# A change to a kernel

A Trainium2 kernel in Tile for eight cores. Each change is traced through the code before it is run; then its result is given, and at the end why.

## The inputs

From the reference program:

~~~python
kernel_name = 'mk_hybrid_d1_jaxref_r8_c45269'
~~~

The reference program's inputs, by name, type and shape, before any split over the cores:

~~~text
L0_attn_a_x: bfloat16 [4, 512, 128]
L0_attn_a_W: bfloat16 [400, 128]
L0_attn_b_Wi: bfloat16 [128, 128]
L0_attn_b_Wf: bfloat16 [128, 128]
L0_attn_b_Wg: bfloat16 [128, 128]
L0_attn_b_conv_i: bfloat16 [128, 4]
L0_attn_b_conv_f: bfloat16 [128, 4]
L0_attn_b_g_norm_weight: bfloat16 [128]
L0_attn_b_Wo: bfloat16 [128, 128]
L0_ffn_gate_w: bfloat16 [8, 128]
L0_ffn_expert_bias: bfloat16 [8]
L0_ffn_w1: bfloat16 [8, 128, 352]
L0_ffn_w2: bfloat16 [8, 352, 128]
L0_ffn_w3: bfloat16 [8, 128, 352]
~~~

## The kernel

This version passes the check below. Lines that stand in the diff are not repeated here, as marked.

~~~python
import numpy as np
import ml_dtypes
from contextlib import ExitStack
import concourse.bass as bass
import concourse.tile as tile
from concourse import mybir
BF, F16, F32 = mybir.dt.bfloat16, mybir.dt.float16, mybir.dt.float32
U32 = mybir.dt.uint32
A = mybir.AluOpType
AF = mybir.ActivationFunctionType
AX = mybir.AxisListType
PSUM = bass.MemoryType.PSUM
GROUP = [list(range(8))]
EPS = 1e-7
LN_EPS = 1e-5
def input_shard_spec():
    return {"L0_attn_a_x": (("core_a", "core_b"), None, None)}
def _consts():
    i = np.arange(128)
    u, s = i[:, None], i[None, :]
    ident = np.eye(128)
# ... lines 22 to 28 stand in the diff
        u = np.arange(128)[:, None]
        tok = 2 * np.arange(64)[None, :] + p
        pref = (u <= tok).astype(float)
# ... lines 32 to 46 stand in the diff
    g = {k[3:]: v for k, v in ins.items()}
    x_d, out = g["attn_a_x"], outs[0]
    V, S, G, T = nc.vector, nc.scalar, nc.gpsimd, nc.tensor
    cst_d = nc.inline_tensor(_consts(), name="cst_tab")
    par_d = nc.inline_tensor(_parity(), name="par_tab")
    mb_d = nc.inline_tensor(_maskbits(), name="mb_tab")
    pid = nc.partition_id()
    par_i = pid % 2
    with ExitStack() as ctx:
        cp = ctx.enter_context(tc.tile_pool(name="cp", bufs=1))
        us = ctx.enter_context(tc.tile_pool(name="us", bufs=2))
# ... lines 58 to 81 stand in the diff
        nc.sync.dma_start(out=ebias[:], in_=g["ffn_expert_bias"].rearrange("(o e) -> o e", o=1).broadcast_to([128, 8]))
        w1t = sb([128, 8, 384], BF, "w1t")
        w3t = sb([128, 8, 384], BF, "w3t")
# ... lines 85 to 93 stand in the diff
            nc.sync.dma_start(out=hw[nm][:], in_=g["attn_b_" + nm][:, :])
        cb = {}
        for nm in ["conv_f", "conv_i"]:
            cb[nm] = sb([128, 128, 4], BF, "cb" + nm)
# ... lines 98 to 108 stand in the diff
        V.memset(one32[:], 1.0)
        P1 = sb([128, 16, 128], F16, "P1")
        P5 = sb([128, 16, 128], F16, "P5")
        G.memset(P1[:, :, 0:64], 0.0)
        G.memset(P5[:, :, 0:64], 0.0)
        G.memset(w1t[:, :, 352:384], 0.0)
        G.memset(w3t[:, :, 352:384], 0.0)
# ... lines 116 to 123 stand in the diff
        T.transpose(wps[:, 384:400], wg_n[:], ident[0:16, 0:16])
        T.transpose(wps[:, 400:408], gw_n[:], ident[0:8, 0:8])
        WT = sb([128, 408], BF, "WT")
        S.copy(out=WT[:], in_=wps[:, 0:408])
# ... lines 128 to 182 stand in the diff
        for k in range(4):
            o = vg[k // 2][:, k % 2, 0:144]
# ... lines 185 to 232 stand in the diff
        O = {}
# ... lines 234 to 252 stand in the diff
            for h in range(8 * h2, 8 * h2 + 8):
                o = O[ci // 2][:, ci % 2, h * 9:h * 9 + 9]
                T.matmul(o, Pt[ci][:, h, :], Vh[:, kb, h, :], start=True, stop=False)
                T.matmul(o, Pt[ci][:, h, :], Vl[:, kb, h, :], start=False, stop=True)
        x1 = [sb([128, 128], F32, "x1_%d" % t) for t in range(2)]
        def combine(t):
            ow = []
            for i in ([0] if t == 0 else [1, 2]):
                o_ = sb([128, 2, 16, 9], F32, "Os%d" % i)
                V.tensor_tensor(out=o_[:].rearrange("p a h d -> p (a h) d"), in0=O[i][:].rearrange("p a (h d) -> p (a h) d", d=9),
                                in1=e2[:, 2 * i:2 * i + 2, :].rearrange("p a h -> p (a h)").unsqueeze(2).broadcast_to([128, 32, 9]), op=A.mult)
                ow.append(o_)
            if t == 1:
# ... lines 266 to 271 stand in the diff
            V.tensor_tensor(out=y[:], in0=o_[:, 0, :, 0:8], in1=rn[:].unsqueeze(2).broadcast_to([128, 16, 8]), op=A.mult)
            V.tensor_tensor(out=x1[t][:], in0=y[:].rearrange("p h d -> p (h d)"), in1=xo[:, t, :], op=A.add)
        ebf = sb([128, 8], F32, "ebf")
        id32 = sb([128, 128], F32, "id32")
        id16 = sb([128, 128], F16, "id16")
        G.tensor_copy(out=ebf[:], in_=ebias[:])
        G.tensor_copy(out=id32[:], in_=ident)
        G.tensor_copy(out=id16[:], in_=ident)
        def rstd(x, nm):
            s6 = sb([128, 6], F32, nm + "s6")
            m2 = sb([128, 2], F32, nm + "m2")
            ve = sb([128, 1], F32, nm + "ve")
            r = sb([128, 1], F32, nm + "r")
            V.bn_stats(out=s6[:], in_=x)
            V.bn_aggr(out=m2[:], in_=s6[:])
# ... lines 287 to 384 stand in the diff
            taps = [[(3, E_(0)), (2, O_(1)), (1, E_(1)), (0, O_(2))], [(3, O_(0)), (2, E_(0)), (1, O_(1)), (0, E_(1))]]
            pr = psO(nm + "pr", (128, 2, 2, 128))
            for w_, wn in enumerate(("Wf", "Wi")):
                for q in range(2):
                    for n_, (k, rhs) in enumerate(taps[q]):
                        T.matmul(pr[:, w_, q, :], cw[wn][:, k, :], rhs, start=(n_ == 0), stop=(n_ == 3))
            Th = sb([128, 256], F32, nm + "Th")
            Fg = sb([128, 256], F32, nm + "Fg")
            si = sb([128, 256], F32, nm + "si")
# ... lines 394 to 459 stand in the diff
~~~

## The check

Each version is built for the chip and then run in the instruction-level simulator with its race detector on. The run must end, and the outputs must be finite and agree with the reference within bounds. A version can fail by a data race, a semaphore race, a deadlock, NaN or inf, wrong values, a read of memory that it has not written, or a refusal by the build. The simulator fills memory that was never written with NaN and refuses most reads of bytes that still belong to an earlier tile. Tile gives a tile its slot at its first write; tiles of one tag take their slots in the order in which the code first writes them, while other ready work may be reordered; a deadlock over slots is found when the kernel is built. The race detector takes semaphore waits and drains, with what follows from them, as order. Queue order serves between TensorE's matmuls and transposes, except in the row-tile case below; on another engine it does not order a compute instruction's write after an earlier compute instruction's read, whatever the distance. It also counts as data races, when nothing orders them, two engines on one PSUM bank and 32-partition quadrant, reads included; two matmuls from different row tiles of one tiling mode into one bank and quadrant; and two Pool instructions in which different Q7 cores both read or both write the same 16 partitions, the cores being counted from each operand's start partition. A wait on an engine's compute instruction covers its earlier compute instructions. Most reads of SBUF or PSUM bytes last written under another tensor's name are refused, padding included.

## Change 1, to the kernel above

~~~diff
--- before.py
+++ after.py
@@ -22,7 +22,7 @@
     cen = np.eye(128) - 1.0 / 128
     m1 = ((u > 63) & (u <= s)).astype(float) - ((u <= 63) & (u > s)).astype(float)
     h = np.repeat((i > 63).astype(float)[:, None], 128, 1)
-    return np.concatenate([ident, cen, m1, h, np.ones((128, 128))], 1).astype(ml_dtypes.bfloat16)
+    return np.concatenate([ident, cen, -m1, h, np.ones((128, 128))], 1).astype(ml_dtypes.bfloat16)
 def _parity():
     out = []
     for p in range(2):
@@ -32,15 +32,17 @@
         m1 = ((u > 63) & (u <= tok)).astype(float) - ((u <= 63) & (u > tok)).astype(float)
         h = np.repeat((u > 63).astype(float), 64, 1)
         one, z = np.ones((128, 64)), np.zeros((128, 64))
-        own = (u == tok).astype(float)
-        mq = np.stack([((np.arange(128) // 8) % 4 == j).astype(float) for j in range(4)], 1)
-        out.append(np.concatenate([m1, h, z, m1, pref, one, z, pref, own, mq], 1))
+        out.append(np.concatenate([m1, h, z, m1, pref, one, z, pref], 1))
     return np.stack(out, 1).astype(ml_dtypes.bfloat16)
 def _maskbits():
     u = np.arange(128)[:, None]
-    out = np.full((128, 2, 128), 0x7FFFFFFF, np.uint32)
+    out = np.full((128, 2, 196), 0x7FFFFFFF, np.uint32)
     for p in range(2):
-        out[:, p, 0:64] = np.where(u <= 2 * np.arange(64)[None, :] + p, 0x7FFFFFFF, 0)
+        tok = 2 * np.arange(64)[None, :] + p
+        out[:, p, 0:64] = np.where(u <= tok, 0x7FFFFFFF, 0)
+        out[:, p, 128:192] = (u == tok).astype(np.float32).view(np.uint32)
+        for j in range(4):
+            out[:, p, 192 + j] = ((np.arange(128) // 8) % 4 == j).astype(np.float32).view(np.uint32)
     return out
 def kernel(tc, ins, outs):
     nc = tc.nc
@@ -58,24 +60,25 @@
         fh = ctx.enter_context(tc.tile_pool(name="fh", bufs=3))
         ps = ctx.enter_context(tc.tile_pool(name="ps", bufs=1, space=PSUM))
         sb = lambda shape, dt, name: cp.tile(shape, dt, name=name)
-        psS = lambda name: ps.tile([128, 2, 512], F32, name=name, tag="S", bufs=2)
+        psS = lambda name: ps.tile([128, 512], F32, name=name, tag="S", bufs=4)
         psM = lambda name, shape=(128, 512), dt=F32: ps.tile(list(shape), dt, name=name, tag="M", bufs=1)
         psO = lambda name, shape=(128, 512), dt=F32: ps.tile(list(shape), dt, name=name, tag="O", bufs=3)
         cst = sb([128, 640], BF, "cst")
-        S.dma_start(out=cst[:], in_=cst_d[:])
-        xn = sb([128, 4, 128], BF, "xn")
-        nc.sync.dma_start(out=xn[:], in_=x_d[0].rearrange("(k p) c -> p k c", p=128))
+        S.dma_start(out=cst[:, 0:256], in_=cst_d[:, 0:256])
         w_n = sb([128, 3, 128], BF, "w_n")
         W_d = g["attn_a_W"]
         nc.sync.dma_start(out=w_n[:], in_=W_d[0:384, :].rearrange("(k p) c -> p k c", p=128))
+        xn = sb([128, 4, 128], BF, "xn")
+        nc.sync.dma_start(out=xn[:], in_=x_d[0].rearrange("(k p) c -> p k c", p=128))
         wg_n = sb([16, 128], BF, "wg_n")
         nc.sync.dma_start(out=wg_n[:], in_=W_d[384:400, :])
         gw_n = sb([8, 128], BF, "gw_n")
-        S.dma_start(out=gw_n[:], in_=g["ffn_gate_w"][:, :])
-        par2 = sb([128, 2, 580], BF, "par2")
+        nc.sync.dma_start(out=gw_n[:], in_=g["ffn_gate_w"][:, :])
+        mb2 = sb([128, 2, 196], U32, "mb2")
+        nc.sync.dma_start(out=mb2[:], in_=mb_d[:])
+        nc.sync.dma_start(out=cst[:, 256:640], in_=cst_d[:, 256:640])
+        par2 = sb([128, 2, 512], BF, "par2")
         nc.sync.dma_start(out=par2[:], in_=par_d[:])
-        mb2 = sb([128, 2, 128], U32, "mb2")
-        nc.sync.dma_start(out=mb2[:], in_=mb_d[:])
         xo = sb([128, 2, 128], BF, "xo")
         nc.sync.dma_start(out=xo[:], in_=x_d[0].rearrange("(t i q) c -> q i t c", t=2, q=2)[bass.ds(par_i, 1)].rearrange("o i t c -> (o i) t c"))
         ebias = sb([128, 8], BF, "ebias")
@@ -85,9 +88,6 @@
         w2t = sb([128, 8, 3, 128], BF, "w2t")
         nc.sync.dma_start(out=w1t[:, :, 0:352], in_=g["ffn_w1"].rearrange("e d f -> d e f"))
         nc.sync.dma_start(out=w3t[:, :, 0:352], in_=g["ffn_w3"].rearrange("e d f -> d e f"))
-        for c in range(3):
-            n = 128 if c < 2 else 96
-            nc.sync.dma_start(out=w2t[0:n, :, c, :], in_=g["ffn_w2"][:, c * 128:c * 128 + n, :].rearrange("e f d -> f e d"))
         hw = {}
         for nm in ["Wf", "Wi", "Wg", "Wo"]:
             hw[nm] = sb([128, 128], BF, "h" + nm)
@@ -98,11 +98,17 @@
             nc.sync.dma_start(out=cb[nm][:], in_=g["attn_b_" + nm].rearrange("(o d) k -> o d k", o=1).broadcast_to([128, 128, 4]))
         gnw = sb([128, 1], BF, "gnw")
         nc.sync.dma_start(out=gnw[:], in_=g["attn_b_g_norm_weight"].rearrange("(d o) -> d o", o=1))
-        ident, CEN, M1, HH, ONE = (cst[:, 128 * k:128 * k + 128] for k in range(5))
+        for c in range(3):
+            n = 128 if c < 2 else 96
+            nc.sync.dma_start(out=w2t[0:n, :, c, :], in_=g["ffn_w2"][:, c * 128:c * 128 + n, :].rearrange("e f d -> f e d"))
+        ident, CEN, M1N, HH, ONE = (cst[:, 128 * k:128 * k + 128] for k in range(5))
+        S.preload_act_table_set("natural_log_exp_and_others")
         one_col = sb([128, 1], F32, "one_col")
         eps_ln = sb([128, 1], F32, "eps_ln")
         mhalf = sb([128, 1], F32, "mhalf")
         one32 = sb([128, 128], F32, "one32")
+        junk = sb([128, 512], BF, "junk")
+        G.memset(junk[:], 0.0)
         V.memset(one_col[:], 1.0)
         V.memset(eps_ln[:], LN_EPS)
         V.memset(mhalf[:], -0.5)
@@ -116,8 +122,13 @@
         G.memset(w2t[96:128, :, 2, :], 0.0)
         EO = sb([128, 2, 258], F16, "EO")
         G.memset(EO[:, :, 0:2], 0.0)
+        def warm(n, cols=512):
+            w_ = psS("warm")
+            for _ in range(n):
+                T.matmul(w_[:, 0:cols], junk[:, 0:128], junk[:, 0:cols], start=True, stop=True)
         def vabs(o, i):
             V.tensor_scalar(out=o.bitcast(U32), in0=i.bitcast(U32), scalar1=0x7FFFFFFF, scalar2=None, op0=A.bitwise_and)
+        warm(8)
         wps = psM("wps", (128, 512), BF)
         for k in range(3):
             T.transpose(wps[:, k * 128:(k + 1) * 128], w_n[:, k, :], ident)
@@ -128,55 +139,58 @@
         xps = psO("xps", (128, 512), BF)
         for k in range(4):
             T.transpose(xps[:, k * 128:(k + 1) * 128], xn[:, k, :], ident)
-        xT = sb([128, 512], BF, "xT")
-        V.tensor_copy(out=xT[:], in_=xps[:])
         st = sb([128, 4, 6], F32, "st")
         mv = sb([128, 4, 2], F32, "mv")
         rs = sb([128, 4], F32, "rs")
         for k in range(4):
             V.bn_stats(out=st[:, k, :], in_=xn[:, k, :])
+        xT = sb([128, 512], BF, "xT")
+        V.tensor_copy(out=xT[:], in_=xps[:])
         for k in range(4):
             V.bn_aggr(out=mv[:, k, :], in_=st[:, k, :])
-        S.activation(out=rs[:], in_=mv[:, :, 1], func=AF.Ln, bias=eps_ln[:])
-        S.activation(out=rs[:], in_=rs[:], func=AF.Exp, scale=-0.5)
         wc = psS("wc")
-        T.matmul(wc[:, 0, 0:408], CEN, WT[:], start=True, stop=True)
+        T.matmul(wc[:, 0:408], CEN, WT[:], start=True, stop=True)
         Wh = sb([128, 400], BF, "Wh")
         Wl = sb([128, 400], BF, "Wl")
         gwT = sb([128, 8], F32, "gwT")
-        S.copy(out=Wh[:], in_=wc[:, 0, 0:400])
-        V.tensor_tensor(out=Wl[:], in0=wc[:, 0, 0:400], in1=Wh[:], op=A.subtract)
-        V.tensor_copy(out=gwT[:], in_=wc[:, 0, 400:408])
-        prs = sb([128, 580], BF, "prs")
+        S.copy(out=Wh[:], in_=wc[:, 0:400])
+        V.tensor_tensor(out=Wl[:], in0=wc[:, 0:400], in1=Wh[:], op=A.subtract)
+        S.activation(out=rs[:], in_=mv[:, :, 1], func=AF.Ln, bias=eps_ln[:])
+        S.activation(out=rs[:], in_=rs[:], func=AF.Exp, scale=-0.5)
+        tab = sb([128, 196], U32, "tab")
+        V.tensor_scalar(out=tab[:], in0=mb2[:, bass.ds(par_i, 1), :].rearrange("p o f -> p (o f)"), scalar1=0x7FFFFFFF,
+                        scalar2=None, op0=A.bitwise_and)
+        mA = tab[:, 0:128]
+        own = tab[:, 128:192].bitcast(F32)
+        mq = tab[:, 192:196].bitcast(F32)
+        prs = sb([128, 512], BF, "prs")
         G.tensor_copy(out=prs[:], in_=par2[:, bass.ds(par_i, 1), :].rearrange("p o f -> p (o f)"))
         DA, DB, PA, PB = (prs[:, 128 * k:128 * k + 128] for k in range(4))
-        mq = sb([128, 4], F32, "mq")
-        own = sb([128, 64], F32, "own")
-        V.tensor_copy(out=own[:], in_=prs[:, 512:576])
-        V.tensor_copy(out=mq[:], in_=prs[:, 576:580])
-        mA = sb([128, 128], U32, "mA")
-        V.tensor_scalar(out=mA[:], in0=mb2[:, bass.ds(par_i, 1), :].rearrange("p o f -> p (o f)"), scalar1=0x7FFFFFFF,
-                        scalar2=None, op0=A.bitwise_and)
-        kq = psS("kq")
-        T.matmul(kq[:, 0, :], Wh[:, 128:256], xT[:], start=True, stop=False)
-        T.matmul(kq[:, 0, :], Wl[:, 128:256], xT[:], start=False, stop=True)
+        kps, qps, rps = psS("kps"), psS("qps"), psM("rps")
         xqT = xT[:].rearrange("c (i q) -> c q i", q=2)[:, bass.ds(par_i, 1), :].rearrange("c o i -> c (o i)")
-        T.matmul(kq[:, 1, 0:256], Wh[:, 0:128], xqT, start=True, stop=False)
-        T.matmul(kq[:, 1, 0:256], Wl[:, 0:128], xqT, start=False, stop=True)
+        T.matmul(kps[:], Wh[:, 128:256], xT[:], start=True, stop=False)
+        T.matmul(qps[:, 0:256], Wh[:, 0:128], xqT, start=True, stop=False)
+        T.matmul(kps[:], Wl[:, 128:256], xT[:], start=False, stop=True)
+        T.matmul(qps[:, 0:256], Wl[:, 0:128], xqT, start=False, stop=True)
         dgr = sb([128, 4, 64], F32, "dgr")
-        V.tensor_tensor(out=dgr[:], in0=own[:].unsqueeze(1).broadcast_to([128, 4, 64]),
+        V.tensor_tensor(out=dgr[:], in0=own.unsqueeze(1).broadcast_to([128, 4, 64]),
                         in1=rs[:].unsqueeze(2).broadcast_to([128, 4, 64]), op=A.mult)
-        T.matmul(kq[:, 1, 256:512], one32[:], dgr[:].rearrange("p a b -> p (a b)"), start=True, stop=True)
+        T.matmul(rps[:, 0:256], one32[:], dgr[:].rearrange("p a b -> p (a b)"), start=True, stop=True)
         KT = sb([128, 512], F16, "KT")
-        S.copy(out=KT[:], in_=kq[:, 0, :])
+        S.copy(out=KT[:], in_=kps[:])
         rr = sb([128, 256], F32, "rr")
-        S.copy(out=rr[:], in_=kq[:, 1, 256:512])
+        S.copy(out=rr[:], in_=rps[:, 0:256])
         QT = sb([128, 4, 256], F16, "QT")
         Qs = sb([128, 256], F16, "Qs")
-        V.tensor_tensor(out=Qs[:], in0=kq[:, 1, 0:256], in1=rr[:], op=A.mult)
+        V.tensor_copy(out=gwT[:], in_=wc[:, 400:408])
+        V.tensor_tensor(out=Qs[:], in0=qps[:, 0:256], in1=rr[:], op=A.mult)
         for j in range(4):
-            (V if j % 2 == 0 else G).tensor_scalar(out=QT[:, j, :], in0=Qs[:], scalar1=mq[:, j:j + 1], scalar2=None, op0=A.mult)
+            V.tensor_scalar(out=QT[:, j, :], in0=Qs[:], scalar1=mq[:, j:j + 1], scalar2=None, op0=A.mult)
         es = sb([128, 4], F32, "es")
+        rs2 = sb([128, 4], F32, "rs2")
+        rs3 = sb([128, 4], F32, "rs3")
+        G.tensor_tensor(out=rs2[:], in0=rs[:], in1=rs[:], op=A.mult)
+        G.tensor_tensor(out=rs3[:], in0=rs2[:], in1=rs[:], op=A.mult)
         V.reciprocal(out=es[:], in_=rs[:])
         V.tensor_scalar(out=es[:], in0=es[:], scalar1=EPS, scalar2=None, op0=A.mult)
         vg = [psO("vg%d" % i, (128, 2, 256)) for i in range(2)]
@@ -185,48 +199,50 @@
             T.matmul(o, xT[:, k * 128:(k + 1) * 128], Wh[:, 256:400], start=True, stop=False)
             T.matmul(o, xT[:, k * 128:(k + 1) * 128], Wl[:, 256:400], start=False, stop=True)
         z = sb([128, 4, 16], F32, "z")
-        for i in range(2):
-            V.tensor_tensor(out=z[:, 2 * i:2 * i + 2], in0=vg[i][:, :, 128:144],
-                            in1=rs[:, 2 * i:2 * i + 2].unsqueeze(2).broadcast_to([128, 2, 16]), op=A.mult)
         az = sb([128, 4, 16], F32, "az")
-        vabs(az[:], z[:])
-        S.activation(out=az[:], in_=az[:], func=AF.Exp, scale=-1.0)
-        S.activation(out=az[:], in_=az[:], func=AF.Ln, bias=one_col[:])
         lg = sb([128, 4, 16], F32, "lg")
         lh = sb([128, 4, 16], BF, "lh")
         ll = sb([128, 4, 16], BF, "ll")
-        V.scalar_tensor_tensor(out=lg[:], in0=z[:], scalar=0.0, in1=az[:], op0=A.min, op1=A.subtract)
-        V.tensor_copy(out=lh[:], in_=lg[:])
-        V.tensor_tensor(out=ll[:], in0=lg[:], in1=lh[:], op=A.subtract)
-        fe = psM("fe")
-        T.matmul(fe[:, 0:64], M1, lh[:].rearrange("p a b -> p (a b)"), start=True, stop=False)
-        T.matmul(fe[:, 0:64], M1, ll[:].rearrange("p a b -> p (a b)"), start=False, stop=True)
-        combos = [[(DA, 0), (PB, 1)], [(DB, 1)],
-                  [(HH, 0), (ONE, 1), (PA, 2), (PB, 3)], [(HH, 1), (PA, 2), (PB, 3)], [(DA, 2), (PB, 3)], [(DB, 3)]]
-        for ci, cl in enumerate(combos):
-            mm = [(m, l[:, k, :]) for (m, k) in cl for l in (lh, ll)]
-            for n_, (m, r) in enumerate(mm):
-                T.matmul(fe[:, 64 + 16 * ci:80 + 16 * ci], m, r, start=(n_ == 0), stop=(n_ == len(mm) - 1))
-        f2 = sb([128, 4, 16], F32, "f2")
-        S.activation(out=f2[:].rearrange("p a b -> p (a b)"), in_=fe[:, 0:64], func=AF.Exp, scale=-1.0)
-        e2 = sb([128, 6, 16], F32, "e2")
-        ec = sb([128, 96], F32, "ec")
-        V.tensor_scalar(out=ec[:], in0=fe[:, 64:160], scalar1=85.0, scalar2=None, op0=A.min)
-        S.activation(out=e2[:].rearrange("p a b -> p (a b)"), in_=ec[:], func=AF.Exp)
+        fx = sb([128, 160], F32, "fx")
+        f2 = fx[:, 0:64].rearrange("p (k h) -> p k h", k=4)
+        e2 = fx[:, 64:160].rearrange("p (c h) -> p c h", c=6)
         Vf = sb([128, 4, 16, 9], F32, "Vf")
         Vh = sb([128, 4, 16, 9], BF, "Vh")
         Vl = sb([128, 4, 16, 9], BF, "Vl")
         f2r = sb([128, 4, 16], F32, "f2r")
-        rsb = rs[:].unsqueeze(2).broadcast_to([128, 4, 16])
-        V.tensor_tensor(out=f2[:], in0=f2[:], in1=rsb, op=A.mult)
-        V.tensor_tensor(out=f2[:], in0=f2[:], in1=rsb, op=A.mult)
-        V.tensor_tensor(out=f2r[:], in0=f2[:], in1=rsb, op=A.mult)
-        G.tensor_copy(out=Vf[:, :, :, 8], in_=f2[:])
-        for k in range(4):
-            V.tensor_tensor(out=Vf[:, k, :, 0:8], in0=vg[k // 2][:, k % 2, 0:128].rearrange("p (h d) -> p h d", d=8),
-                            in1=f2r[:, k, :].unsqueeze(2).broadcast_to([128, 16, 8]), op=A.mult)
-        V.tensor_copy(out=Vh[:], in_=Vf[:])
-        V.tensor_tensor(out=Vl[:], in0=Vf[:], in1=Vh[:], op=A.subtract)
+        def values():
+            for i in range(2):
+                V.tensor_tensor(out=z[:, 2 * i:2 * i + 2], in0=vg[i][:, :, 128:144],
+                                in1=rs[:, 2 * i:2 * i + 2].unsqueeze(2).broadcast_to([128, 2, 16]), op=A.mult)
+            vabs(az[:], z[:])
+            S.activation(out=az[:], in_=az[:], func=AF.Exp, scale=-1.0)
+            S.activation(out=az[:], in_=az[:], func=AF.Ln, bias=one_col[:])
+            yield
+            V.scalar_tensor_tensor(out=lh[:], in0=z[:], scalar=0.0, in1=az[:], op0=A.min, op1=A.subtract)
+            V.scalar_tensor_tensor(out=lg[:], in0=z[:], scalar=0.0, in1=az[:], op0=A.min, op1=A.subtract)
+            V.tensor_tensor(out=ll[:], in0=lg[:], in1=lh[:], op=A.subtract)
+            yield
+            fe = psM("fe")
+            T.matmul(fe[:, 0:64], M1N, lh[:].rearrange("p a b -> p (a b)"), start=True, stop=False)
+            T.matmul(fe[:, 0:64], M1N, ll[:].rearrange("p a b -> p (a b)"), start=False, stop=True)
+            combos = [[(DA, 0), (PB, 1)], [(DB, 1)],
+                      [(HH, 0), (ONE, 1), (PA, 2), (PB, 3)], [(HH, 1), (PA, 2), (PB, 3)], [(DA, 2), (PB, 3)], [(DB, 3)]]
+            for ci, cl in enumerate(combos):
+                mm = [(m, l[:, k, :]) for (m, k) in cl for l in (lh, ll)]
+                for n_, (m, r) in enumerate(mm):
+                    T.matmul(fe[:, 64 + 16 * ci:80 + 16 * ci], m, r, start=(n_ == 0), stop=(n_ == len(mm) - 1))
+            S.activation(out=fx[:], in_=fe[:, 0:160], func=AF.Exp)
+            S.preload_act_table_set("silu_and_others")
+            yield
+            V.tensor_tensor(out=f2r[:], in0=f2, in1=rs3[:].unsqueeze(2).broadcast_to([128, 4, 16]), op=A.mult)
+            G.tensor_tensor(out=Vf[:, :, :, 8], in0=f2, in1=rs2[:].unsqueeze(2).broadcast_to([128, 4, 16]), op=A.mult)
+            for i in range(2):
+                for k in (2 * i, 2 * i + 1):
+                    V.tensor_tensor(out=Vf[:, k, :, 0:8], in0=vg[i][:, k % 2, 0:128].rearrange("p (h d) -> p h d", d=8),
+                                    in1=f2r[:, k, :].unsqueeze(2).broadcast_to([128, 16, 8]), op=A.mult)
+                G.tensor_copy(out=Vh[:, 2 * i:2 * i + 2], in_=Vf[:, 2 * i:2 * i + 2])
+                G.tensor_tensor(out=Vl[:, 2 * i:2 * i + 2], in0=Vf[:, 2 * i:2 * i + 2], in1=Vh[:, 2 * i:2 * i + 2], op=A.subtract)
+            yield
         Pt = [sb([128, 16, 128], F16, "P0"), P1] + [sb([128, 16, 128], F16, "P%d" % i) for i in (2, 3, 4)] + [P5]
         CB = [(0, 0, 128, True), (1, 64, 128, True), (0, 128, 256, False), (1, 128, 256, False),
               (2, 128, 256, True), (3, 192, 256, True)]
@@ -234,19 +250,19 @@
         def scores(ci, h2):
             kb, c0, c1, masked = CB[ci]
             n = c1 - c0
-            s_ = psS("s")
+            u = us.tile([128, 2, 4, n], F32, name="u%d" % n)
             for b in range(2):
                 q = 2 * h2 + b
                 r = slice(32 * q, 32 * q + 32)
-                T.matmul(s_[:, b, 0:4 * n], KT[r, kb * 128:(kb + 1) * 128], QT[r, :, c0:c1], start=True, stop=True)
-            u = us.tile([128, 2, 4, n], F32, name="u%d" % n)
-            sv = s_[:, :, 0:4 * n]
+                s_ = psS("s")
+                T.matmul(s_[:, 0:4 * n], KT[r, kb * 128:(kb + 1) * 128], QT[r, :, c0:c1], start=True, stop=True)
+                if masked:
+                    m = mA[:, 0:n].unsqueeze(1).broadcast_to([128, 4, n])
+                    V.tensor_tensor(out=u[:, b].bitcast(U32), in0=s_[:, 0:4 * n].rearrange("p (j n) -> p j n", j=4).bitcast(U32),
+                                    in1=m, op=A.bitwise_and)
+                else:
+                    vabs(u[:, b].rearrange("p j n -> p (j n)"), s_[:, 0:4 * n])
             uv = u[:].rearrange("p b j n -> p (b j) n")
-            if masked:
-                m = mA[:, 0:n].unsqueeze(1).unsqueeze(1).broadcast_to([128, 2, 4, n])
-                V.tensor_tensor(out=u[:].bitcast(U32), in0=sv.rearrange("p b (j n) -> p b j n", j=4).bitcast(U32), in1=m, op=A.bitwise_and)
-            else:
-                vabs(u[:].rearrange("p b j n -> p b (j n)"), sv)
             S.activation(out=Pt[ci][:, 8 * h2:8 * h2 + 8, 128 - n:128], in_=uv, func=AF.Square, bias=es[:, kb:kb + 1])
         def pv(ci, h2):
             kb = CB[ci][0]
@@ -266,6 +282,7 @@
                 V.tensor_tensor(out=ow[0][:], in0=ow[0][:], in1=ow[1][:], op=A.add)
             o_ = ow[0]
             V.tensor_tensor(out=o_[:, 0], in0=o_[:, 0], in1=o_[:, 1], op=A.add)
+            yield
             rn = sb([128, 16], F32, "rn%d" % t)
             y = sb([128, 16, 8], F32, "y%d" % t)
             V.reciprocal(out=rn[:], in_=o_[:, 0, :, 8])
@@ -287,98 +304,117 @@
             V.tensor_scalar(out=ve[:], in0=m2[:, 1:2], scalar1=LN_EPS, scalar2=None, op0=A.add)
             G.tensor_tensor(out=r[:], in0=ve[:], in1=mhalf[:], op=A.pow)
             return m2, r
-        def prologue(x, nm):
+        def prologue(x, nm, res):
             M = psM(nm + "M")
             T.transpose(M[:, 0:128], x[:], id32[:])
             xTr = sb([128, 128], F32, nm + "xT")
             S.copy(out=xTr[:], in_=M[:, 0:128])
+            m2, r = rstd(x[:], nm)
             T.matmul(M[:, 128:136], xTr[:], gwT[:], start=True, stop=True)
-            m2, r = rstd(x[:], nm)
+            yield
             x16 = sb([128, 128], F16, nm + "x16")
             mx = sb([128, 1], F32, nm + "mx")
             V.tensor_reduce(out=mx[:], in_=M[:, 128:136], axis=AX.X, op=A.max)
+            yield
             d = sb([128, 8], F32, nm + "d")
             V.tensor_scalar(out=d[:], in0=M[:, 128:136], scalar1=mx[:], scalar2=r[:], op0=A.subtract, op1=A.mult)
             th = sb([128, 8], F32, nm + "th")
             S.activation(out=th[:], in_=d[:], func=AF.Tanh, scale=0.5)
-            V.tensor_scalar(out=x16[:], in0=x[:], scalar1=m2[:, 0:1], scalar2=r[:], op0=A.subtract, op1=A.mult)
+            yield
             V.tensor_scalar(out=d[:], in0=th[:], scalar1=-1.0, scalar2=1.0, op0=A.mult, op1=A.add)
             V.reciprocal(out=d[:], in_=d[:])
             ex = sb([128, 8], F32, nm + "ex")
             sm = sb([128, 1], F32, nm + "sm")
             V.scalar_tensor_tensor(out=ex[:], in0=th[:], scalar=1.0, in1=d[:], op0=A.add, op1=A.mult, accum_out=sm[:])
-            V.reciprocal(out=sm[:], in_=sm[:])
-            sc = sb([128, 8], F32, nm + "sc")
             sbi = sb([128, 8], F32, nm + "sbi")
             m8 = sb([128, 8], F32, nm + "m8")
             ws = sb([128, 8], F32, nm + "ws")
-            V.scalar_tensor_tensor(out=sbi[:], in0=ex[:], scalar=sm[:], in1=ebf[:], op0=A.mult, op1=A.add)
-            V.tensor_scalar(out=sc[:], in0=ex[:], scalar1=sm[:], scalar2=None, op0=A.mult)
+            rsm = sb([128, 1], F32, nm + "rsm")
+            V.scalar_tensor_tensor(out=sbi[:], in0=ebf[:], scalar=sm[:], in1=ex[:], op0=A.mult, op1=A.add)
+            V.reciprocal(out=rsm[:], in_=sm[:])
             V.max(out=m8[:], in_=sbi[:])
-            V.scalar_tensor_tensor(out=ws[:], in0=sbi[:], scalar=m8[:, 1:2], in1=sc[:], op0=A.is_ge, op1=A.mult)
+            V.tensor_tensor(out=rsm[:], in0=rsm[:], in1=r[:], op=A.mult)
+            V.scalar_tensor_tensor(out=ws[:], in0=sbi[:], scalar=m8[:, 1:2], in1=ex[:], op0=A.is_ge, op1=A.mult)
+            V.tensor_scalar(out=x16[:], in0=x[:], scalar1=m2[:, 0:1], scalar2=rsm[:], op0=A.subtract, op1=A.mult)
+            yield
             dg = fh.tile([128, 8, 128], F16, name="dg", bufs=2)
-            for e in range(8):
-                if e < 6:
+            for e in (0, 1, 4, 5, 2, 6, 3, 7):
+                if e in (3, 7):
+                    S.activation(out=dg[:, e, :], in_=id16[:], func=AF.Copy, scale=ws[:, e:e + 1])
+                else:
                     V.tensor_scalar(out=dg[:, e, :], in0=id16[:], scalar1=ws[:, e:e + 1], scalar2=None, op0=A.mult)
-                else:
-                    S.activation(out=dg[:, e, :], in_=id16[:], func=AF.Copy, scale=ws[:, e:e + 1])
             xs = fh.tile([128, 8, 128], F16, name="xs", bufs=2)
-            xp = psS(nm + "xp")
+            xp = [psS(nm + "xp") for b in range(2)]
             for b in range(2):
-                T.matmul(xp[:, b, :], x16[:], dg[:, 4 * b:4 * b + 4, :].rearrange("p e n -> p (e n)"), start=True, stop=True)
-            S.copy(out=xs[:, 0:4, :], in_=xp[:, 0, :].rearrange("p (e n) -> p e n", e=4))
-            V.tensor_copy(out=xs[:, 4:8, :], in_=xp[:, 1, :].rearrange("p (e n) -> p e n", e=4))
-            return xs
-        def ffn(xs, x, xout, nm):
+                T.matmul(xp[b][:], x16[:], dg[:, 4 * b:4 * b + 4, :].rearrange("p e n -> p (e n)"), start=True, stop=True)
+            yield
+            S.copy(out=xs[:, 0:4, :], in_=xp[0][:].rearrange("p (e n) -> p e n", e=4))
+            V.tensor_copy(out=xs[:, 4:8, :], in_=xp[1][:].rearrange("p (e n) -> p e n", e=4))
+            res.append(xs)
+            yield
+        def ffn(res, x, xout, nm):
+            xs = res[0]
             acc = psO(nm + "acc", (128, 128))
+            hhs = {}
+            def w2(un):
+                for n_ in range(4):
+                    e, c = (4 * un + n_) // 3, (4 * un + n_) % 3
+                    T.matmul(acc[:], hhs[un][:, n_ * 128:(n_ + 1) * 128], w2t[:, e, c, :],
+                             start=(un == 0 and n_ == 0), stop=(un == 5 and n_ == 3))
             for un in range(6):
                 ch = [((4 * un + n_) // 3, (4 * un + n_) % 3) for n_ in range(4)]
-                a = psS(nm + "a")
-                for w_, b in ((w1t, 0), (w3t, 1)):
+                a = [psS(nm + "a%d" % b) for b in range(2)]
+                for b, w_ in enumerate((w1t, w3t)):
                     for n_, (e, c) in enumerate(ch):
-                        T.matmul(a[:, b, n_ * 128:(n_ + 1) * 128], w_[:, e, c * 128:(c + 1) * 128], xs[:, e, :], start=True, stop=True)
+                        T.matmul(a[b][:, n_ * 128:(n_ + 1) * 128], w_[:, e, c * 128:(c + 1) * 128], xs[:, e, :], start=True, stop=True)
                 sl = fh.tile([128, 512], F32, name="sl")
-                hh = fh.tile([128, 512], F16, name="hh")
-                S.activation(out=sl[:], in_=a[:, 0, :], func=AF.Silu)
-                V.tensor_tensor(out=hh[:], in0=sl[:], in1=a[:, 1, :], op=A.mult)
-                for n_, (e, c) in enumerate(ch):
-                    T.matmul(acc[:], hh[:, n_ * 128:(n_ + 1) * 128], w2t[:, e, c, :],
-                             start=(un == 0 and n_ == 0), stop=(un == 5 and n_ == 3))
+                hhs[un] = fh.tile([128, 512], F16, name="hh")
+                S.activation(out=sl[:], in_=a[0][:], func=AF.Silu)
+                if un:
+                    w2(un - 1)
+                V.tensor_tensor(out=hhs[un][:], in0=sl[:], in1=a[1][:], op=A.mult)
+                yield
+            w2(5)
             V.tensor_tensor(out=xout, in0=acc[:], in1=x[:], op=A.add)
+            yield
         cw = {}
-        for nm, cn in (("Wf", "conv_f"), ("Wi", "conv_i")):
-            cw[nm] = sb([128, 4, 128], F16, "cw" + nm)
-            for k in range(4):
-                G.tensor_tensor(out=cw[nm][:, k, :], in0=hw[nm][:], in1=cb[cn][:, :, k], op=A.mult)
         wo = sb([128, 128], F16, "wo")
-        gn32 = sb([128, 1], F32, "gn32")
-        G.tensor_scalar(out=gn32[:], in0=gnw[:], scalar1=-0.5, scalar2=None, op0=A.mult)
-        G.tensor_scalar(out=wo[:], in0=hw["Wo"][:], scalar1=gn32[:], scalar2=None, op0=A.mult)
+        def hgrn_weights():
+            for nm, cn in (("Wf", "conv_f"), ("Wi", "conv_i")):
+                cw[nm] = sb([128, 4, 128], F16, "cw" + nm)
+                for k in range(4):
+                    G.tensor_tensor(out=cw[nm][:, k, :], in0=hw[nm][:], in1=cb[cn][:, :, k], op=A.mult)
+            gn32 = sb([128, 1], F32, "gn32")
+            G.tensor_scalar(out=gn32[:], in0=gnw[:], scalar1=-0.5, scalar2=None, op0=A.mult)
+            G.tensor_scalar(out=wo[:], in0=hw["Wo"][:], scalar1=gn32[:], scalar2=None, op0=A.mult)
         x2 = [sb([128, 128], F32, "x2_%d" % t) for t in range(2)]
         x3 = [sb([128, 128], F32, "x3_%d" % t) for t in range(2)]
+        x4 = [sb([128, 128], BF, "x4_%d" % t) for t in range(2)]
         sg = [sb([128, 128], F32, "sg_%d" % t) for t in range(2)]
         hS = sb([128, 512], F32, "hS")
-        def exchange(t):
+        every = [sb([128, 8, 128], F16, "every%d" % t) for t in range(2)]
+        fin = [sb([128, 8, 128], BF, "fin%d" % t) for t in range(2)]
+        def send(t, cc):
             nm = "l2%d" % t
             m2, r = rstd(x2[t][:], nm)
+            yield
             xh = sb([128, 128], F16, nm + "xh")
             V.tensor_scalar(out=xh[:], in0=x2[t][:], scalar1=m2[:, 0:1], scalar2=r[:], op0=A.subtract, op1=A.mult)
             tp = psM(nm + "tp", (128, 512), F16)
             T.transpose(tp[:, 0:128], xh[:], id16[:])
+            yield
             mine = sb([128, 128], F16, nm + "mine")
             V.tensor_copy(out=mine[:], in_=tp[:, 0:128])
-            every = sb([128, 8, 128], F16, nm + "every")
-            with tc.collective(replica_groups=GROUP, shared_outs=[every[:]], sems=1) as cc:
-                (recv,) = cc.sems
-                inc = cc.remote_dma_broadcast_einops(every[:], mine[:], remote_sem=recv, repeat="R p f -> S p R f")
-                cc.wait_inc(recv, inc, acquire=[every[:]])
+            cc.remote_dma_broadcast_einops(every[t][:], mine[:], remote_sem=cc.sems[t], repeat="R p f -> S p R f")
             gp = psM(nm + "gp")
             T.matmul(gp[:, 0:128], hw["Wg"][:], mine[:], start=True, stop=True)
             S.activation(out=sg[t][:], in_=gp[:, 0:128], func=AF.Silu)
-            ev = every[:].rearrange("p (b q) f -> p b q f", q=2)
+            yield
+        def hgrn(t, cc):
+            nm = "hg%d" % t
+            cc.wait_inc(cc.sems[t], 16, acquire=[every[t][:]])
+            ev = every[t][:].rearrange("p (b q) f -> p b q f", q=2)
             V.tensor_copy(out=EO[:, :, 2 + 128 * t:130 + 128 * t], in_=ev[:, bass.ds(pid // 2, 1), :, :].rearrange("p o q f -> p (o q) f"))
-        def hgrn(t):
-            nm = "hg%d" % t
             b0 = 2 + 128 * t
             E_ = lambda sh: EO[:, 0, b0 - sh:b0 + 128 - sh]
             O_ = lambda sh: EO[:, 1, b0 - sh:b0 + 128 - sh]
@@ -394,66 +430,86 @@
             il = lambda t_: t_[:].rearrange("p (i q) -> p q i", q=2)
             S.activation(out=il(Th), in_=pr[:, 0], func=AF.Tanh, scale=0.5)
             S.activation(out=il(si), in_=pr[:, 1], func=AF.Silu)
+            yield
             V.tensor_scalar(out=Fg[:], in0=Th[:], scalar1=0.5, scalar2=0.5, op0=A.mult, op1=A.add)
             V.scalar_tensor_tensor(out=si[:], in0=Th[:], scalar=1.0, in1=si[:], op0=A.subtract, op1=A.mult)
             V.tensor_tensor_scan(out=hS[:, 256 * t:256 * t + 256], data0=Fg[:], data1=si[:],
                                  initial=(0.0 if t == 0 else hS[:, 255:256]), op0=A.mult, op1=A.add)
+            yield
             ho = hS[:, 256 * t:256 * t + 256].rearrange("p (i q) -> p q i", q=2)[:, bass.ds(par_i, 1), :].rearrange("p o i -> p (o i)")
             sq = sb([128, 128], F32, nm + "sq")
             o2 = sb([128, 128], F16, nm + "o2")
             S.activation(out=sq[:], in_=ho, func=AF.Square)
             V.tensor_tensor(out=o2[:], in0=ho, in1=sg[t][:], op=A.mult)
-            op_ = psM(nm + "op")
+            op_ = psS(nm + "op")
             T.matmul(op_[:, 128:129], sq[:], one_col[:], start=True, stop=True)
             T.matmul(op_[:, 0:128], o2[:], wo[:], start=True, stop=True)
             ve = sb([128, 1], F32, nm + "ve")
             r = sb([128, 1], F32, nm + "r")
             V.tensor_scalar(out=ve[:], in0=op_[:, 128:129], scalar1=0.25 / 128, scalar2=LN_EPS, op0=A.mult, op1=A.add)
             G.tensor_tensor(out=r[:], in0=ve[:], in1=mhalf[:], op=A.pow)
+            yield
             V.scalar_tensor_tensor(out=x3[t][:], in0=op_[:, 0:128], scalar=r[:], in1=x2[t][:], op0=A.mult, op1=A.add)
-        x4 = [sb([128, 128], BF, "x4_%d" % t) for t in range(2)]
-        def gather(t):
-            fin = sb([128, 8, 128], BF, "fin%d" % t)
-            with tc.collective(replica_groups=GROUP, shared_outs=[fin[:]], sems=1) as cc:
-                (recv,) = cc.sems
-                inc = cc.remote_dma_broadcast_einops(fin[:], x4[t][:], remote_sem=recv, repeat="R p f -> S p R f")
-                cc.wait_inc(recv, inc, acquire=[fin[:]])
+            yield
+        def gather_send(t, cc):
+            cc.remote_dma_broadcast_einops(fin[t][:], x4[t][:], remote_sem=cc.sems[2 + t], repeat="R p f -> S p R f")
+        def gather_out(t, cc):
+            cc.wait_inc(cc.sems[2 + t], 16, acquire=[fin[t][:]])
             nc.sync.dma_start(out=out.rearrange("b (t i q) c -> t i b (q c)", t=2, q=2)[t],
-                              in_=fin[:].rearrange("p (b q) c -> p b (q c)", q=2))
-        O[0] = psO("O0", (128, 2, 144))
-        for h2 in range(2):
-            for ci in (0, 1):
-                scores(ci, h2)
-        for i in (1, 2):
-            O[i] = psO("O%d" % i, (128, 2, 144))
-        for h2 in range(2):
-            for ci in (0, 1):
-                pv(ci, h2)
-            scores(2, h2)
-        combine(0)
-        for h2 in range(2):
-            pv(2, h2)
-            scores(3, h2)
-        for h2 in range(2):
-            pv(3, h2)
-            scores(4, h2)
-        xs0 = prologue(x1[0], "m0")
-        for h2 in range(2):
-            pv(4, h2)
-            scores(5, h2)
-        for h2 in range(2):
-            pv(5, h2)
-        combine(1)
-        xs1 = prologue(x1[1], "m1")
-        ffn(xs0, x1[0], x2[0][:], "f0")
-        exchange(0)
-        ffn(xs1, x1[1], x2[1][:], "f1")
-        exchange(1)
-        hgrn(0)
-        hgrn(1)
-        xs0 = prologue(x3[0], "n0")
-        xs1 = prologue(x3[1], "n1")
-        ffn(xs0, x3[0], x4[0][:], "g0")
-        gather(0)
-        ffn(xs1, x3[1], x4[1][:], "g1")
-        gather(1)
+                              in_=fin[t][:].rearrange("p (b q) c -> p b (q c)", q=2))
+        def mix(*gens, pat):
+            for c in pat:
+                next(gens[int(c)], None)
+            for ge in gens:
+                for _ in ge:
+                    pass
+        def attention():
+            order = [(0, 0), (1, 0), (0, 1), (1, 1)] + [(ci, h2) for ci in (2, 3, 4, 5) for h2 in (0, 1)]
+            for n_, g_ in enumerate(order):
+                scores(*g_)
+                if n_ == 3:
+                    for i in range(3):
+                        O[i] = psO("O%d" % i, (128, 2, 144))
+                if n_ >= 4:
+                    pv(*order[n_ - 4])
+                yield
+            for g_ in order[-4:]:
+                pv(*g_)
+            yield
+        sched = tc.manual_schedule(engines={mybir.EngineType.PE, mybir.EngineType.Activation, mybir.EngineType.DVE, mybir.EngineType.Pool})
+        r0, r1 = [], []
+        with sched:
+            va, at = values(), attention()
+            for c in "vavavava":
+                next(va if c == "v" else at, None)
+            hgrn_weights()
+            for _ in range(4):
+                next(at)
+            cm, pro = combine(0), prologue(x1[0], "m0", r0)
+            for c in "ccapapappapp":
+                next({"c": cm, "a": at, "p": pro}[c], None)
+            for ge in (cm, pro):
+                for _ in ge:
+                    pass
+            cc_ctx = tc.collective(replica_groups=GROUP, shared_outs=[every[0][:], every[1][:], fin[0][:], fin[1][:]], sems=4)
+            with cc_ctx as cc:
+                f0 = ffn(r0, x1[0], x2[0][:], "f0")
+                for _ in at:
+                    pass
+                mix(combine(1), f0, pat="0101")
+                mix(prologue(x1[1], "m1", r1), f0, pat="01010101")
+                f1 = ffn(r1, x1[1], x2[1][:], "f1")
+                s0, s1 = send(0, cc), send(1, cc)
+                mix(s0, f1, pat="010101")
+                mix(hgrn(0, cc), s1, pat="0101010")
+                r0, r1 = [], []
+                h1, n0 = hgrn(1, cc), prologue(x3[0], "n0", r0)
+                mix(h1, n0, pat="0101010101")
+                g0, n1 = ffn(r0, x3[0], x4[0][:], "g0"), prologue(x3[1], "n1", r1)
+                mix(n1, g0, pat="01010101")
+                gather_send(0, cc)
+                for _ in ffn(r1, x3[1], x4[1][:], "g1"):
+                    pass
+                gather_send(1, cc)
+                gather_out(0, cc)
+                gather_out(1, cc)
~~~

### Trace

1. Diff in order:
- `_consts`: M1 becomes `-m1`. `_parity` loses own/mq (580 to 512 columns). `_maskbits` grows to 196 words.
- `psS` becomes one bank with bufs=4 (was two banks with bufs=2).
- DMAs are reordered and `cst` is loaded in two parts. `junk`, `warm` and table preloads are added.
- `tab` replaces `mA`, `own` and `mq`. kq is split into `kps`, `qps`, `rps`.
- `values()` generator: fused Exp into `fx`, with the 85 clamp gone. `scores` uses one S tile per b.
- `prologue` gets new normalisation, `ffn` delays `w2`, and send/hgrn/gather run under one collective with four semaphores.
- `mix` and `manual_schedule` fix the emission order.

2. Tables. The `_parity` pieces m1, h, z, m1, pref, one, z, pref are 8 x 64 = 512, which matches `par2` [128,2,512] and `prs`. `mb2` is [128,2,196]: 0:64 mask, 64:128 all 0x7FFFFFFF, 128:192 own, 192:196 mq, all filled. The AND with 0x7FFFFFFF keeps 1.0 (0x3F800000) and 0.0. `own` and `mq` are bitcasts of the same tile `tab`, so the bytes are read under the name that wrote them. `cst[:, 0:256]` holds ident and CEN; 256:640 holds the other three. Both ranges are loaded before `M1N`, `HH` and `ONE` are read.

3. PSUM total: S 4 + M 1 + O 3 = 8 banks, 16 KiB per partition. It fits exactly, as 2x2+1+3 did.

4. S slots at the start: warm, wc, kps, qps take four. Does the first `s_` find one? `warm` has no reader, so its release follows its matmuls. wc's last reader is `V.tensor_copy(out=gwT[:], in_=wc[:, 400:408])`, ahead of the scores. kps and qps are read into KT and Qs. All of these stand earlier in the code.

5. Row tiles. Scores with q=0 and q=1 use partitions 0:32 and 32:64, hence different row tiles. Each b now calls `psS("s")`, and two live tiles never share a bank. On reuse, the new matmul follows the DVE read of the old tile, which itself waited for the old matmul. For the bank `warm` used, scores wait for KT, copied by ScalarE after the kps matmul; a wait on that matmul covers the earlier warm ones. The row-tile hazard is closed.

6. Decay math. `M1N` negates the sums, so `S.activation(out=fx[:], in_=fe[:, 0:160], func=AF.Exp)` gives the old f2 in 0:64 and e2 in 64:160. The matmuls write all 160 columns. `lh` is now written in bf16 from the same fp32 expression, and `ll = lg - lh` holds. rs2 and rs3 reproduce f2·rs² and f2·rs³. Can e2 overflow without the clamp? Its positive part sums at most 63 values of -lg (u<=63, u>tok), while f2, never clamped, sums up to 64 over u=64..127. Similar token counts give similar magnitudes, so overflow would have threatened f2 as well; the input scale is not printed, which leaves a small risk.

7. Pool operands. `Vf[:, :, :, 8]`, Vh, Vl, rs2 and rs3 are all SBUF, with start partition 0 throughout, so each core keeps its own 16 partitions. No Pool operand is in PSUM.

8. Attention order. `"vavavava"` runs four value steps and n=0..3. The four `next(at)` run n=4..7, with pv(0,0), (1,0), (0,1), (1,1). Vh and Vl were written in value step 4. O0 is first written at n=4; xps, vg0 and vg1 all have their last reads earlier. `combine(0)` follows the last pv of O0. In `"ccapapappapp"` four a's run n=8..11, pv (2,*) and (3,*) into O1; `for _ in at` then runs pv (4,*) and (5,*) into O2. combine(1) comes after that.

9. `mix` drains every generator it is handed, so does f0 end in `mix(combine(1), f0, pat="0101")`? Yes: the trailing loop exhausts it, and the next mix sees `next(gens[1], None)` return None. The emitted program is less interleaved but complete: x2[0] is written before `send(0, cc)`. f1 reads r1 lazily, after m1's prologue appended to it. The rebinding `r0, r1 = [], []` does not touch the lists already passed.

10. Slot liveness under the fixed order:
- S: xp holds two across a yield while scores or ffn take two, so four at most. `op_` is one plus xp two during h1/n0.
- M: the prologue's M is live over yields, but it is mixed only with at, ffn or hgrn, none of which takes M. send's tp is read before gp is written.
- O: f0acc is first written in un=1, after O0 was released. Later acc and pr tiles come one at a time.
- fh: hh has two live of three; xs has two of two (r0 with r1), and n0's xs comes after f0.
Each slot wait points to an instruction earlier in the code, so no cycle of slots forms.

11. ffn delay: un=0 skips w2; un=1 runs w2(0) with `start`; un=5 runs w2(4); after the loop w2(5) ends with `stop`. All 24 chunks are accumulated, in a bank no other group uses while it is open.

12. Prologue. sbi becomes ebf·sum + ex, that is sum times the old value. The sum is positive (at least 1, since the maximum d is 0), so the top two are unchanged. ws drops 1/sum and x16 gains it through `rsm = r/sum`; the product into xs is the same. The sum lies between 1 and 8, harmless in F16. `sm` is no longer inverted in place, so `rsm` and sbi read the right value.

13. Collective. sems[0] and [1] serve `every`, [2] and [3] serve `fin`, one broadcast each, so no wait can be met by another's increment. Every core emits send 0 before waiting on sems[0], and send 1 is fully emitted before h1's wait; the cross-core waits point backwards. Is 16 the right count? The old code passed the returned `inc`, whose value is not printed. If eight senders each raised the semaphore by 16, waiting for 16 would let partial data through; if each adds 2, the total is 16. The Trainium skill does not say how a remote broadcast divides its increment. No printed line contradicts 16.

14. hgrn's data: EO columns 2..129 are written for t=0 and 130..257 for t=1, and t=1's shifted reads touch columns written at t=0. `cw` and `wo` are filled by `hgrn_weights()` before any hgrn. `op_` now sits in an S bank, with its two matmuls on disjoint columns; the second start clears bits, not data.

15. Weighing. No certain fault appears on any path. The riskiest new access is the read of `every[t]` after `cc.wait_inc(cc.sems[t], 16, acquire=[every[t][:]])`: the acquire closes it in order, while the constant cannot be proven from the printed lines. The lost clamp ranks next. The forecast is that the version passes, a count mismatch being the main alternative.

Verdict before the run: it passes the check (chance of passing: 76 in 100).

### Result

The version passed the check.

## Why change 1 passed

A near version deadlocked:

~~~text
concourse.bass_interp.DeadlockException: Deadlock detected!
Tile hg0op_1057 (needed by I-1058, InstMatmult from kernel.py::445) is waiting for a slot of tag 'M' of pool 'ps' (bufs=1); all of that tag's slots are held by l21tp_1051.
If the tiles on a line above must be live at the same time, raise bufs= for their tag or give some of them another tag.
Core 0, ins I-1059, InstMatmult from kernel.py::446 deadlocked waiting for instruction I-1058, InstMatmult from kernel.py::445 to start in instruction I-1059
Core 0, ins I-1062, InstTensorScalarPtr from kernel.py::449 deadlocked waiting for instruction I-1059, InstMatmult from kernel.py::446 to complete in instruction I-1062
[cut]
~~~

From that version to this one:

~~~diff
--- before.py
+++ after.py
@@ -442,5 +442,5 @@
             S.activation(out=sq[:], in_=ho, func=AF.Square)
             V.tensor_tensor(out=o2[:], in0=ho, in1=sg[t][:], op=A.mult)
-            op_ = psM(nm + "op")
+            op_ = psS(nm + "op")
             T.matmul(op_[:, 128:129], sq[:], one_col[:], start=True, stop=True)
             T.matmul(op_[:, 0:128], o2[:], wo[:], start=True, stop=True)
~~~

The riskiest place is `mix(hgrn(0, cc), s1, pat="0101010")` under `tc.manual_schedule`. Digits four and five emit send(1)'s second step, which transposes into `tp = psM(nm + "tp", ...)`, then hgrn(0)'s third step, which writes `op_`. Only digit six emits `V.tensor_copy(out=mine[:], in_=tp[:, 0:128])`, the last reader of tp.

Tag M has `bufs=1`. In the near version `op_ = psM(nm + "op")` shares that slot, and the message says so: `hg0op_1057` waits for a slot held by `l21tp_1051`. I-1058 therefore cannot start; the second matmul I-1059 waits for it to start, and I-1062, at line 449 the `ve` tensor_scalar that reads op_, waits for I-1059. The `mine` copy stands behind `ve` in the fixed DVE order, so the slot is never freed (the copy itself is not among the printed lines of the message).

`op_ = psS(nm + "op")` removes the wait. S has four slots, and f1 was drained by the earlier mix.

The old kernel also used psM, but called `exchange(1)` wholly before `hgrn(0)` and had no manual schedule.

The rule is the message's and the code's: a tile whose slot is released only by an instruction fixed behind one that needs that tile deadlocks. It is found while building, so nothing reaches a chip.

The trace in hindsight. The forecast was right. Step 10 decided it, with "mixed only with at, ffn or hgrn, none of which takes M", true only because op_ is in S. It did not name the pair that broke the near version, send(1)'s tp live while hgrn(0) writes op_; step 14 noted the new bank without saying why.

Step 10 is false at "xp holds two across a yield while scores or ffn take two": the patterns run prologue steps five and six back to back, so nothing comes between. "op_ is one plus xp two during h1/n0" is also false: op_ is last read in h1's fourth step, before n0's fifth writes xp.

Step 13's count was left open; eight senders adding 2 each give 16. Step 6's clamp doubt is settled for the test's inputs only.

To carry over. When generators are interleaved under a manual schedule, list for each single-buffer PSUM tag the tiles live across every yield, and check that no other generator's step in between first writes a tile of that tag.
